# A change to a kernel

A Trainium2 kernel in raw Bass. Each change is traced through the code before it is run; then its result is given, and at the end why.

## The inputs

The reference program's inputs, by name, type and shape:

~~~text
x: float32 [3125, 128]
src: int32 [53125]
dst: int32 [53125]
edge_attr_128: float32 [53125, 128]
L0_gnn_W_fs: float32 [128, 64]
L0_gnn_b_fs: float32 [64]
L0_gnn_W_gn: float32 [128, 128]
L0_gnn_b_gn: float32 [128]
L0_gnn_W_gin: float32 [64, 128]
L0_gnn_b_gin: float32 [128]
L1_gnn_u: float32 [16, 128]
L1_gnn_W1: float32 [128, 512]
L1_gnn_b1: float32 [128]
L1_gnn_W2: float32 [128, 384]
L1_gnn_b2: float32 [128]
~~~

## The kernel

This version passes the check below. Parts that the changes do not touch are left out, as marked.

~~~python
import concourse.bass as bass
from concourse import mybir
from contextlib import ExitStack
N_NODES, N_EDGES, F, FE = 3125, 53125, 128, 64
P = 128
NT = -(-N_NODES // P)
NPAD = NT * P
TG = 4
GROUPS = [range(t, min(t + TG, NT)) for t in range(0, NT, TG)]
NG = len(GROUPS)
AHEAD = 2
LAG = 3
CH = 512
TPC = CH // P
RING = 4
RING2 = 8
NCH = -(-N_EDGES // (CH * RING2)) * RING2
EPAD = NCH * CH
HALF = EPAD // 2
NCH1 = NCH // 2
EC = EPAD // P
TPG = TPC - 1
NSPLIT = 3
QUARTERS = [range(NT * n // RING, NT * (n + 1) // RING) for n in range(RING)]
NHOT = NCH // RING - 1
HC = EC // NCH1
PAIR = 2
XTRA = NCH1 // RING - 1
XK = 1
XJ = TPG - 1
EPS = 1e-5
DST_PAD = NPAD
WARM_UP = (36, 24)
MID = 2048
SKIP = 1 << 17
def gnn_program(nc, x, src1, src_hot1, src2, src_hot2, dst, edge_t, w_fs, b_fs, w_gn, b_gn, w_gin, b_gin, u, w1_t, b1,
                w2_t, b2, out):
    fp32, bf16, i32, u8 = mybir.dt.float32, mybir.dt.bfloat16, mybir.dt.int32, mybir.dt.uint8
    fp16 = mybir.dt.float16
    ALU = mybir.AluOpType
    ACT = mybir.ActivationFunctionType
    with ExitStack() as ctx:
        def sb(name, shape, dt=fp32):
            return ctx.enter_context(nc.sbuf_tensor(name, shape, dt))
        def sem(name):
            return ctx.enter_context(nc.semaphore(name))
        def sems(name, n):
            return [sem(f"{name}{i}") for i in range(n)]
        p_tab = nc.dram_tensor("p_tab", (NPAD, FE), fp32).ap()
        b_tab = nc.dram_tensor("b_tab", (NPAD, F), fp32).ap()
        same_dram = nc.dram_tensor("same_dram", (1, EPAD), u8).ap()
        max_rows = nc.dram_tensor("max_rows", (HALF, 2 * FE), fp32).ap()
        seed_rows = nc.dram_tensor("seed_rows", (EPAD, F), fp32).ap()
        sum_rows = nc.dram_tensor("sum_rows", (EPAD, F), fp32).ap()
# ... lines 55 to 86 left out
        res = agg2_t[:, 1, :, :, :]
        node_wide = agg2_t[:, :, :, :, :].rearrange("p a k t e -> p (a k t e)").bitcast(fp16)[:, 0:NT * P]
        node_wide = node_wide.rearrange("p (t e) -> p t e", t=NT)
        agg2_t = agg2_t[:, 0, :, :, :]
# ... lines 91 to 105 left out
        sizes = [2 * NT * NSPLIT * FE, 2 * 2 * NT * 2 * P, 4 * NT * FE, 2 * NT * P]
        ends = [sum(sizes[:n + 1]) for n in range(len(sizes))]
        parts, hot_src, rest, hot_x = (same2[:, e - n:e].bitcast(dt)
                                       for e, n, dt in zip(ends, sizes, (bf16, bf16, fp32, bf16)))
        hot_x = hot_x.rearrange("p (t e) -> p t e", t=NT)
        parts = parts.rearrange("p (t c) -> p t c", t=NT)
        hot_src = hot_src.rearrange("p (k t h e) -> p k t h e", k=2, t=NT, h=2)
        rest = rest.rearrange("p (t f) -> p t f", t=NT)
        src_i = sb("src_i", [P, NCH1, 2], i32)
        src_m = sb("src_m", [P, 2, 2], fp16)
        row_parts = sb("row_parts", [P, 2, NSPLIT, 2, FE], bf16)
        row_parts2 = row_parts[:, 0, :, :, :].rearrange("p s h f -> p s (h f)")
        src_x = sb("src_x", [P, XTRA], i32)
        src_mx = sb("src_mx", [P, 1], fp16)
        src_wx = sb("src_wx", [P, P], fp16)
        x_low = sb("x_low", [P, FE])
        src_i2 = sb("src_i2", [P, NHOT], i32)
        src_m2 = sb("src_m2", [P, 1], fp16)
        hot_lo = sb("hot_lo", [P, 2, HC // PAIR, P, PAIR], bf16)
        hot_hi = sb("hot_hi", [P, 2, HC // PAIR, NT, PAIR], bf16)
        ones = sb("ones", [P, P])
        upto = sb("upto", [P, NT])
        before = sb("before", [P, NT])
        seg_begin = sb("seg_begin", [P, NT])
        seg_end = sb("seg_end", [P, NT])
        seg_count = sb("seg_count", [P, NT])
        empty = sb("empty", [P, NT])
# ... lines 133 to 144 left out
        rows = sb("rows", [P, RING2, TPC, F])
        edges = sb("edges", [P, RING, CH])
        dst_now, dst_before, dst_hi_i, dst_lo_i = (edges[:, k, 0:EC].bitcast(i32) for k in range(RING))
        seeds = sb("seeds", [P, RING, TPC, F])
        zeros = seeds[:, 0:2, :, :].rearrange("p k r f -> p (k r f)")
        fill = sb("fill", [P, 2, CH])
        msg = sb("msg", [P, 2, CH])
        scan = sb("scan", [P, 2, CH])
        back = sb("back", [P, RING, CH])
        ps = [ctx.enter_context(nc.psum_tensor(f"ps{i}", [P, 2 * CH], fp32)) for i in range(4)]
        bank = [ps[i // 2][:, (i % 2) * CH:(i % 2 + 1) * CH] for i in range(8)]
        hist = bank[4][:, 0:NT]
        seg_ps = bank[4][:, P:P + 2 * NT]
        row_psx = bank[7][:, 0:NSPLIT * FE]
        src_psx = bank[6][:, P:P + P // 2].bitcast(fp16)
        bias_ps = bank[5][:, 0:2 * F]
        src_ps2 = bank[6][:, 0:P // 2].bitcast(fp16)
        row_ps2 = bank[7][:, 0:NSPLIT * F]
        row_ps = bank[5][:, 0:2 * NSPLIT * FE]
        src_ps = bank[6][:, 0:P].bitcast(fp16).rearrange("p (h e) -> p h e", h=2)
        x_loaded = sems("x_loaded", NG)
        w0_loaded = sem("w0_loaded")
        w12_loaded = sem("w12_loaded")
        dst_loaded = sem("dst_loaded")
        mid_loaded = sem("mid_loaded")
# ... lines 170 to 201 left out
        node_wide_ready = sem("node_wide_ready")
        idents_ready = sem("idents_ready")
        src_loaded = sem("src_loaded")
        hi_made = sem("hi_made")
        rest_made = sem("rest_made")
        mid_made = sem("mid_made")
        parts_ready = sem("parts_ready")
        staged = sem("staged")
        spread = sem("spread")
        hot_src_ready = sem("hot_src_ready")
        row_made = sem("row_made")
        staged_x = sem("staged_x")
        copied_x = sem("copied_x")
        hotx_ready = sem("hotx_ready")
        quarterx_done = sem("quarterx_done")
        x_half = sem("x_half")
        x_summed = sem("x_summed")
        row_split = sem("row_split")
        b_hi_made = sem("b_hi_made")
        b_rest_made = sem("b_rest_made")
        b_mid_made = sem("b_mid_made")
        b_parts_ready = sem("b_parts_ready")
        staged2 = sem("staged2")
        spread2 = sem("spread2")
        hot2_ready = sem("hot2_ready")
# ... lines 227 to 275 left out
        def gathers1(k, n):
            return (2 * TPG - 1) * n + 1 if k == XK else 2 * TPG * n
        def gathers2(k):
            return (TPC - 1, int(k == 0)) if k % RING == 0 else (TPC, 0)
        @block.sync
        def _(sp):
            x_v = x.rearrange("(t p) f -> p t f", p=P)
            def load_row(to, row, done):
                sp.dma_start(to, row.unsqueeze(0).to_broadcast([P, to.shape[-1]])).then_inc(done, 16)
            for q, g in enumerate(GROUPS):
                sp.dma_start(xs[:, g.start:g.stop, :], x_v[:, g.start:g.stop, :]).then_inc(x_loaded[q], 16)
# ... lines 287 to 300 left out
            def feed1(i, k):
                g = RING * i + k
                if not isinstance(i, int):
                    sp.wait_ge(got1[k], 16 * gathers1(k, i))
                sp.dma_start(pick[:, k, 0:2 * TPG], src1[bass.ds(g, 1), :, :].rearrange("o p c -> (o p) c")
                             ).then_inc(pick1_loaded[k], 16)
            def zero1(i, k):
                g = RING * i + k
                sp.dma_start(seed_blocks[bass.ds(g, 1), :, :].rearrange("o p c -> (o p) c"), zeros[:, :]
                             ).then_inc(zeroed, 16)
# ... lines 311 to 315 left out
            for q, g in enumerate(GROUPS):
                sp.wait_ge(p_relued, q + 1)
                sp.dma_start(p_v[:, g.start:g.stop, :], p_out[:, g.start:g.stop, :]).then_inc(p_stored, 16)
            sp.dma_start(mid_i[:, :], dst[0:1, HALF:HALF + 1].to_broadcast([P, 1])).then_inc(mid_loaded, 16)
            load_row(bias_g2[:, 0, :], b_gn, w12_loaded)
            load_row(bias_g2[:, 1, :], b_gin, w12_loaded)
# ... lines 322 to 339 left out
            for k in range(RING):
                sp.wait_ge(stored1[k], 16 * (NCH1 // RING))
            sp.dma_start(carry[:, :], max_rows[HALF - 1:HALF, 0:FE].to_broadcast([P, FE])).then_inc(carry_loaded, 16)
            b_v = b_tab.rearrange("(t p) f -> p t f", p=P)
            sp.wait_ge(row_made, NCH1)
            sp.wait_ge(quarterx_done, RING * XTRA)
            piece = EPAD // NG // P * P
            for q, g in enumerate(GROUPS):
                e0, e1 = q * piece, (q + 1) * piece if q + 1 < NG else EPAD
                sp.wait_ge(agg_got[q], 16 * len(g))
                sp.dma_start(same2[:, e0:e1], same_dram[0:1, e0:e1].to_broadcast([P, e1 - e0])).then_inc(same2_loaded, 16)
                sp.wait_ge(b_ready, q + 1)
                sp.dma_start(b_v[:, g.start:g.stop, :], ab[:, g.start:g.stop, F:2 * F]).then_inc(b_stored, 16)
            seed_chunks = seed_rows.rearrange("(c p r) f -> c p (r f)", p=P, r=TPC)
            def pick2(i, k):
                c = RING2 * i + k
                if not isinstance(i, int):
                    each, more = gathers2(k)
                    sp.wait_ge(got2[k], 16 * (each * i + more))
                elif k < RING:
                    sp.wait_ge(got1[k], 16 * gathers1(k, NCH1 // RING))
                sp.dma_start(pick[:, k, 0:TPC], src2[bass.ds(c, 1), :, :].rearrange("o p c -> (o p) c")
                             ).then_inc(pick2_loaded[k], 16)
# ... lines 363 to 452 left out
            def gather2(i, k):
                c = RING2 * i + k
                pool.wait_ge(pick2_loaded[k], 16 * i + 16)
                if not isinstance(i, int):
                    pool.wait_ge(summed, c - RING2 + 1)
                pool.sem_inc(turn, 1)
                each, more = gathers2(k)
                for j in range(each + more if isinstance(i, int) else each):
                    nc.gpsimd.indirect_dma_start(
                        out=rows[:, k, j, :], out_offset=None, in_=b_tab[:, :],
                        in_offset=bass.IndirectOffsetOnAxis(ap=pick[:, k, j:j + 1], axis=0),
                    ).then_inc(got2[k], 16)
# ... lines 465 to 478 left out
        def _(act):
            def norm_std(q, phase):
                n, g = phase * NG + q, GROUPS[q]
                act.wait_ge(var_done, n + 1)
                nc.scalar.activation(std[:, g.start:g.stop], mv[:, g.start:g.stop, 1], ACT.Sqrt,
                                     bias=eps[:, 0:1]).then_inc(std_done, 1)
            def relu_ht(q, phase):
                n, g = phase * NG + q, GROUPS[q]
                act.wait_ge(ht_made, n + 1)
                nc.scalar.activation(ht[:, g.start:g.stop, :].rearrange("p t f -> p (t f)"),
                                     bank[n % 2][:, 0:len(g) * P], ACT.Relu).then_inc(ht_ready, 1)
            act.wait_ge(dve_consts, 1)
            nc.scalar.activation(std[:, 0:1], eps[:, 0:1], ACT.Sqrt).then_inc(act_warm, 1)
# ... lines 492 to 506 left out
            def store1(i, k):
                g = RING * i + k
                act.wait_ge(back1, g + 1)
                if not (isinstance(i, int) and i == 0):
                    act.wait_ge(stored1[k], 16 * i)
                nc.scalar.copy(back[:, k, :], bank[2 + k % 2]).then_inc(copied1, 1)
                act.wait_ge(copied1, g + 1)
                act.dma_start(max_chunks[bass.ds(g, 1), :, :].rearrange("o p c -> (o p) c"), back[:, k, :]
                              ).then_inc(stored1[k], 16)
            def split_row(i, k):
                g = RING * i + k
                act.wait_ge(row_made, g + 1)
                if not (isinstance(i, int) and g < 2):
                    act.wait_ge(rows_t, g - 1)
                nc.scalar.copy(row_parts[:, k % 2, :, :, :],
                               row_ps.rearrange("p (h s f) -> p s h f", h=2, s=NSPLIT)).then_inc(row_split, 1)
# ... lines 523 to 534 left out
            def copy_agg1(q):
                m = len(GROUPS[q])
                act.wait_ge(agg1_turned, q + 1)
                if q >= 2:
                    act.wait_ge(gin_done, q - 1)
                nc.scalar.copy(agg1_t[:, q % 2, 0:m, :].rearrange("p t f -> p (t f)"), bank[2][0:FE, 0:m * P]
                               ).then_inc(agg1_t_ready, 1)
# ... lines 542 to 544 left out
            for q, g in enumerate(GROUPS):
# ... lines 546 to 549 left out
                nc.scalar.copy(ab[:, g.start:g.stop, F:2 * F],
                               bank[6][:, 0:len(g) * F].rearrange("p (t f) -> p t f", f=F)).then_inc(b_ready, 1)
                if q + AHEAD < NG:
                    norm_std(q + AHEAD, 1)
            sum_chunks = sum_rows.rearrange("(c p r) f -> c p (r f)", p=P, r=TPC)
            def relu2(i, k):
                c = RING2 * i + k
                act.wait_ge(pre_ready, c + 1)
                nc.scalar.activation(msg[:, k % 2, :], msg[:, k % 2, :], ACT.Relu).then_inc(relued, 1)
            def store2(i, k):
                c, k4 = RING2 * i + k, k % RING
                act.wait_ge(back2, c + 1)
                if not (isinstance(i, int) and c < RING):
                    act.wait_ge(stored2[k4], 32 * i + 16 * (k // RING))
                nc.scalar.copy(back[:, k4, :], bank[4 + k % 2]).then_inc(copied2, 1)
                act.wait_ge(copied2, c + 1)
                act.dma_start(sum_chunks[bass.ds(c, 1), :, :].rearrange("o p c -> (o p) c"), back[:, k4, :]
                              ).then_inc(stored2[k4], 16)
            def split_row2(i, k):
                pe_rows = 2 * i + k // RING
                act.wait_ge(quarter_done, RING * (pe_rows + 1))
                if not (isinstance(i, int) and i == 0):
                    act.wait_ge(summed, RING * pe_rows + 1)
                nc.scalar.copy(row_parts2.rearrange("p s f -> p (s f)"), row_ps2).then_inc(row2_split, 1)
            def finish2(i, k, last=False):
                if k % RING == RING - 1 and not (last and k >= RING):
                    split_row2(i, k)
                relu2(i, k)
                if not (isinstance(i, int) and i == 0 and k == 0):
                    store2(i if k else i - 1, (k - 1) % RING2)
# ... lines 580 to 583 left out
            for q, g in enumerate(GROUPS):
                act.wait_ge(b_rest_made, q + 1)
                nc.scalar.copy(b_parts[:, g.start:g.stop, F:2 * F], h[:, q % 2, 0:len(g), :]).then_inc(b_mid_made, 1)
            for k in range(RING2):
                finish2(0, k)
# ... lines 589 to 602 left out
        def _(dve):
# ... lines 604 to 606 left out
            dve.wait_ge(iota_ready, 1)
            nc.vector.tensor_scalar(node_m[:, :], node_i[:, :], MID, None, ALU.subtract).then_inc(node_m_ready, 1)
            def norm_stats(q, phase):
                n, g = phase * NG + q, GROUPS[q]
                for t in g:
                    last = nc.vector.bn_stats(stats[:, t, :], xs[:, t, :])
                last.then_inc(stats_done, 1)
                dve.wait_ge(stats_done, n + 1)
                for t in g:
                    last = nc.vector.bn_aggr(mv[:, t, :], stats[:, t, :])
                last.then_inc(var_done, 1)
            def norm_scale(q, phase):
                n, g = phase * NG + q, GROUPS[q]
                g0, g1 = g.start, g.stop
                dve.wait_ge(std_done, n + 1)
                nc.vector.reciprocal(rstd[:, g0:g1], std[:, g0:g1]).then_inc(rstd_done, 1)
                dve.wait_ge(rstd_done, n + 1)
                nc.vector.scalar_tensor_tensor(out=shift[:, g0:g1], in0=mv[:, g0:g1, 0], scalar=-1.0,
                                               in1=rstd[:, g0:g1], op0=ALU.mult, op1=ALU.mult
                                               ).then_inc(norm_ready, 1)
            def make_p(q):
                g = GROUPS[q]
                m = len(g)
                dve.wait_ge(p_made, q + 1)
                nc.vector.tensor_tensor(p_out[:, g.start:g.stop, :],
                                        bank[2 + q % LAG][:, 0:m * FE].rearrange("p (t f) -> p t f", f=FE),
                                        bias_p[:, :].unsqueeze(1).to_broadcast([P, m, FE]), ALU.add).then_inc(p_pre, 1)
                dve.wait_ge(p_pre, q + 1)
                nc.vector.tensor_scalar_max(p_out[:, g.start:g.stop, :], p_out[:, g.start:g.stop, :], 0.0
                                            ).then_inc(p_relued, 1)
# ... lines 637 to 659 left out
            nc.vector.tensor_copy(ident_h[:, :], ident[:, :]).then_inc(idents_ready, 1)
            def stage(i, k):
                g = RING * i + k
                if not (isinstance(i, int) and g < 2):
                    dve.wait_ge(spread, g - 1)
                nc.vector.tensor_scalar(src_m[:, k % 2, :], src_i[:, bass.ds(g, 1), :].rearrange("p o h -> p (o h)"),
                                        MID, None, ALU.subtract).then_inc(staged, 1)
            def hots(i, k):
                g = RING * i + k
                dve.wait_ge(spread, g + 1)
                if not (isinstance(i, int) and g < 2):
                    dve.wait_ge(row_made, g - 1)
                nc.vector.tensor_tensor(hot_src[:, k % 2, :, :, :],
                                        src_ps.unsqueeze(1).to_broadcast([P, NT, 2, P]),
                                        node_wide[:, :, :].unsqueeze(2).to_broadcast([P, NT, 2, P]), ALU.is_equal
                                        ).then_inc(hot_src_ready, 1)
            def stage_x(n):
                if not (isinstance(n, int) and n == 0):
                    dve.wait_ge(spread, RING * n - 2)
                nc.vector.tensor_scalar(src_mx[:, :], src_x[:, bass.ds(n, 1)], MID, None, ALU.subtract
                                        ).then_inc(staged_x, 1)
            def copy_x(n):
                dve.wait_ge(spread, RING * n + 2 if not (isinstance(n, int) and n == 0) else 1)
                if not (isinstance(n, int) and n == 0):
                    dve.wait_ge(hotx_ready, RING * n)
                nc.vector.tensor_copy(src_wx[:, :], src_psx).then_inc(copied_x, 1)
            def hots_x(n, k):
                g = QUARTERS[k]
                dve.wait_ge(copied_x, n + 1)
                if not (isinstance(n, int) and n == 0):
                    dve.wait_ge(quarterx_done, RING * (n - 1) + k + 1)
                nc.vector.tensor_tensor(hot_x[:, g.start:g.stop, :],
                                        src_wx[:, :].unsqueeze(1).to_broadcast([P, len(g), P]),
                                        node_wide[:, g.start:g.stop, :], ALU.is_equal).then_inc(hotx_ready, 1)
            def add_x(n):
                dve.wait_ge(quarterx_done, RING * (n + 1))
                nc.vector.tensor_copy(x_low[:, :], row_psx[:, 2 * FE:]).then_inc(x_half, 1)
                dve.wait_ge(x_half, 2 * n + 1)
                nc.vector.tensor_tensor(x_low[:, :], row_psx[:, FE:2 * FE], x_low[:, :], ALU.add).then_inc(x_half, 1)
                dve.wait_ge(x_half, 2 * n + 2)
                dve.wait_ge(rows_t, RING * n + XK + 1)
                nc.vector.tensor_tensor(rows[:, XK, XJ, FE:], row_psx[:, 0:FE], x_low[:, :], ALU.add
                                        ).then_inc(x_summed, 1)
            dve.wait_ge(src_loaded, 48)
            stage(0, 0)
            stage(0, 1)
            stage_x(0)
            dve.wait_ge(node_wide_ready, 1)
            hots(0, 0)
            copy_x(0)
            dve.wait_ge(hi_made, 1)
            nc.vector.tensor_tensor(rest[:, :, :], p_out[:, :, :], parts[:, :, 0:FE], ALU.subtract).then_inc(rest_made, 1)
            for q, g in enumerate(GROUPS):
                dve.wait_ge(g_made, q + 1)
                dve.wait_ge(h_ready, q + 1)
                nc.vector.tensor_tensor(xs[:, g.start:g.stop, :], xs[:, g.start:g.stop, :],
                                        bank[q % 2][:, 0:len(g) * F].rearrange("p (t f) -> p t f", f=F), ALU.add
                                        ).then_inc(x0_added, 1)
                if q == NG // 2:
                    dve.wait_ge(mid_made, 1)
                    nc.vector.tensor_tensor(parts[:, :, 2 * FE:], rest[:, :, :], parts[:, :, FE:2 * FE], ALU.subtract
                                            ).then_inc(parts_ready, 1)
            nc.vector.tensor_scalar(dst_hi_i[:, :], dst_now[:, :], 7, None, ALU.arith_shift_right)
            nc.vector.tensor_scalar(dst_lo_i[:, :], dst_now[:, :], P - 1, None, ALU.bitwise_and).then_inc(split_dst, 1)
            dve.wait_ge(split_dst, 1)
            nc.vector.tensor_copy(dst_hi[:, :], dst_hi_i[:, :])
            nc.vector.tensor_copy(dst_lo[:, :], dst_lo_i[:, :])
            dve.wait_ge(iota_ready, 1)
            nc.vector.tensor_copy(iota_bf[:, :, :], iota_i[:, :].unsqueeze(2).to_broadcast([P, P, PAIR]))
            nc.vector.tensor_copy(node_f[:, :], node_i[:, :])
            dve.wait_ge(mid_loaded, 16)
            nc.vector.tensor_copy(mid_f[:, :], mid_i[:, :]).then_inc(split_dst, 1)
            dve.wait_ge(split_dst, 2)
            nc.vector.tensor_scalar(is_mid[:, :], node_f[:, :], mid_f[:, 0:1], None, ALU.is_equal)
            dve.wait_ge(w12_loaded, 16 * 8)
            nc.vector.tensor_copy(u0_wide[:, :], u0[:, 0:1].to_broadcast([P, P])).then_inc(u0_ready, 1)
            nc.vector.tensor_tensor(bias_g[:, :], bias_g2[:, 0, :], bias_g2[:, 1, :], ALU.add).then_inc(bias_ready, 1)
            dve.wait_ge(bias_made, 1)
            nc.vector.tensor_tensor(bias_a[:, :], bias_ps[:, 0:F], bias_12[:, 0, :], ALU.add)
            nc.vector.tensor_tensor(bias_y[:, :], bias_ps[:, F:], bias_12[:, 1, :], ALU.add).then_inc(bias_ready, 1)
            def scan1(i, k):
                g = RING * i + k
                peeled = isinstance(i, int) and i == 0
                if not peeled or k >= 2:
                    dve.wait_ge(hist_added, g - 1)
                sets = HC // PAIR
                nc.vector.tensor_tensor(hot_hi[:, k % 2, :, :, :],
                                        dst_hi[:, bass.ds(HC * g, HC)].rearrange("p (s o c) -> p s o c", s=sets, o=1)
                                        .to_broadcast([P, sets, NT, PAIR]),
                                        iota_bf[:, 0:NT, :].unsqueeze(1).to_broadcast([P, sets, NT, PAIR]),
                                        ALU.is_equal)
                nc.vector.tensor_tensor(hot_lo[:, k % 2, :, :, :],
                                        dst_lo[:, bass.ds(HC * g, HC)].rearrange("p (s o c) -> p s o c", s=sets, o=1)
                                        .to_broadcast([P, sets, P, PAIR]),
                                        iota_bf[:, :, :].unsqueeze(1).to_broadcast([P, sets, P, PAIR]),
                                        ALU.is_equal).then_inc(hot_ready, 1)
                if not peeled or k > 0:
                    dve.wait_ge(scanned1, g)
                if not peeled or k >= 2:
                    dve.wait_ge(back1, g - 1)
                dve.wait_ge(rows_t, g + 1)
                nc.vector.tensor_tensor_scan(scan[:, k % 2, :], same1[:, bass.ds(CH * g, CH)], bank[k % 2],
                                             scan[:, (k + 1) % 2, CH - 1:CH], ALU.mult, ALU.max
                                             ).then_inc(scanned1, 1)
            dve.wait_ge(same1_loaded, 32)
            stage(0, 2)
            hots(0, 1)
            hots_x(0, 0)
            stage(0, 3)
            def work1(i, k, builds=True, ahead=True):
                scan1(i, k)
                if k == 0 and not (isinstance(i, int) and i == 0):
                    add_x(i - 1)
                if ahead or k + 2 < RING:
                    hots(i + (k + 2) // RING, (k + 2) % RING)
                if k == RING - 1 and builds and ahead:
                    copy_x(i + 1)
                if (builds and ahead) or (ahead and k + 1 < RING):
                    hots_x(i + (k + 1) // RING, (k + 1) % RING)
                if k == 1 and builds and ahead:
                    stage_x(i + 1)
                if ahead:
                    stage(i + 1, k)
            for k in range(RING):
                work1(0, k)
            with dve.Fori(1, NCH1 // RING - 2) as i:
                for k in range(RING):
                    work1(i, k)
            for k in range(RING):
                work1(NCH1 // RING - 2, k, builds=False)
            for k in range(RING):
                work1(NCH1 // RING - 1, k, builds=False, ahead=False)
            step = [0]
            def link(ins):
                step[0] += 1
                ins.then_inc(seg_step, 1)
                dve.wait_ge(seg_step, step[0])
            dve.wait_ge(hist_done, 1)
            link(nc.vector.tensor_copy(seg_count[:, :], hist))
            dve.wait_ge(seg_moved, 1)
            link(nc.vector.tensor_tensor_scan(upto[:, :], zeros_bf[:, 0:NT], seg_ps[:, NT:], 0.0, ALU.add, ALU.add))
            link(nc.vector.tensor_tensor(before[:, :], upto[:, :], seg_ps[:, NT:], ALU.subtract))
            link(nc.vector.tensor_tensor(seg_begin[:, :], before[:, :], seg_ps[:, 0:NT], ALU.add))
            link(nc.vector.tensor_tensor(seg_end[:, :], seg_begin[:, :], seg_count[:, :], ALU.add))
            nc.vector.tensor_scalar(empty[:, :], seg_count[:, :], 0.0, None, ALU.is_equal)
            nc.vector.tensor_scalar(filled[:, :], seg_count[:, :], 0.0, None, ALU.is_gt)
            link(nc.vector.tensor_scalar(last_f[:, :], seg_end[:, :], -1.0, 0.0, ALU.add, ALU.max))
            link(nc.vector.tensor_scalar(upper[:, :], last_f[:, :], float(HALF), float(1 - EPAD), ALU.is_ge, ALU.mult))
            link(nc.vector.scalar_tensor_tensor(out=max_at_f[:, :], in0=last_f[:, :], scalar=2.0, in1=upper[:, :],
# ... lines 809 to 815 left out
            dve.wait_ge(carry_loaded, 16)
            link(nc.vector.tensor_tensor(carried[:, :, :], carry[:, :].unsqueeze(1).to_broadcast([P, NT, FE]),
                                         is_mid[:, :].unsqueeze(2).to_broadcast([P, NT, FE]), ALU.mult))
            dve.wait_ge(bias_ready, 2)
            dve.wait_ge(x0_added, NG)
            nc.vector.tensor_tensor(xs[:, :, :], xs[:, :, :], bias_g[:, :].unsqueeze(1).to_broadcast([P, NT, F]),
                                    ALU.add).then_inc(bias_ready, 1)
            nstep = [0]
            def nlink(ins):
                nstep[0] += 1
                ins.then_inc(node_step, 1)
                dve.wait_ge(node_step, nstep[0])
            def clean_agg1(q):
                g0, g1 = GROUPS[q].start, GROUPS[q].stop
                dve.wait_ge(agg_got[q], 16 * (g1 - g0))
                nlink(nc.vector.tensor_tensor(agg1[:, g0:g1, :], agg1[:, g0:g1, :],
                                              filled[:, g0:g1].unsqueeze(2).to_broadcast([P, g1 - g0, FE]), ALU.mult))
                nc.vector.tensor_tensor(agg1[:, g0:g1, :], agg1[:, g0:g1, :], carried[:, g0:g1, :], ALU.max
                                        ).then_inc(agg1_ready, 1)
            def add_gin(q):
                g0, g1 = GROUPS[q].start, GROUPS[q].stop
                dve.wait_ge(gin_done, q + 1)
                nc.vector.tensor_tensor(xs[:, g0:g1, :], xs[:, g0:g1, :],
                                        bank[3][:, 0:(g1 - g0) * F].rearrange("p (t f) -> p t f", f=F), ALU.add
                                        ).then_inc(x1_ready, 1)
                dve.wait_ge(x1_ready, q + 1)
            def norm(q):
                n = NG + q
                norm_scale(q, 1)
                dve.wait_ge(norm_ready, n + 1)
                dve.wait_ge(ht_made, n - 1)
                for j, t in enumerate(GROUPS[q]):
                    last = nc.vector.tensor_scalar(h[:, n % 2, j, :], xs[:, t, :], rstd[:, t:t + 1], shift[:, t:t + 1],
                                                   ALU.mult, ALU.add)
                last.then_inc(h_ready, 1)
# ... lines 851 to 870 left out
            def fill2(i, k):
                c = RING2 * i + k
                peeled = isinstance(i, int) and i == 0
                dve.wait_ge(seeds_t, c + 1)
                if not peeled or k > 0:
                    dve.wait_ge(filled2, c)
                nc.vector.tensor_tensor_scan(fill[:, k % 2, :], same2[:, bass.ds(CH * c, CH)], bank[k % 2],
                                             fill[:, (k + 1) % 2, CH - 1:CH], ALU.mult, ALU.add
                                             ).then_inc(filled2, 1)
            def join2(i, k):
                c = RING2 * i + k
                peeled = isinstance(i, int) and i == 0
                dve.wait_ge(summed, c + 1)
                dve.wait_ge(filled2, c + 1)
                if not peeled or k >= 2:
                    dve.wait_ge(scanned2, c - 1)
                nc.vector.tensor_tensor(msg[:, k % 2, :], fill[:, k % 2, :], bank[2 + k % 2], ALU.add
                                        ).then_inc(pre_ready, 1)
            def scan2(i, k):
                c = RING2 * i + k
                peeled = isinstance(i, int) and i == 0
                dve.wait_ge(relued, c + 1)
                if not peeled or k > 0:
                    dve.wait_ge(scanned2, c)
                if not peeled or k >= 2:
                    dve.wait_ge(back2, c - 1)
                nc.vector.tensor_tensor_scan(scan[:, k % 2, :], same2[:, bass.ds(CH * c, CH)], msg[:, k % 2, :],
                                             scan[:, (k + 1) % 2, CH - 1:CH], ALU.mult, ALU.add
                                             ).then_inc(scanned2, 1)
            def stage2(n):
                if not (isinstance(n, int) and n == 0):
                    dve.wait_ge(spread2, n)
                nc.vector.tensor_scalar(src_m2[:, :], src_i2[:, bass.ds(n, 1)], MID, None, ALU.subtract
                                        ).then_inc(staged2, 1)
            def hots2(i, k):
                c, g = RING2 * i + k, QUARTERS[k % RING]
                dve.wait_ge(spread2, 2 * i + k // RING + 1)
                if not (isinstance(i, int) and c < RING):
                    dve.wait_ge(quarter_done, c - RING + 1)
                nc.vector.tensor_tensor(hot_src2[:, g.start:g.stop, :],
                                        src_ps2.unsqueeze(1).to_broadcast([P, len(g), P]),
                                        node_wide[:, g.start:g.stop, :], ALU.is_equal).then_inc(hot2_ready, 1)
            def work2(i, k, last=False):
                fill2(i, k)
                if not (isinstance(i, int) and i == 0 and k == 0):
                    scan2(i if k else i - 1, (k - 1) % RING2)
                join2(i, k)
                if not (last and k + 2 >= RING):
                    hots2(i + (k + 2) // RING2, (k + 2) % RING2)
                if k % RING == 0 and not last:
                    stage2(2 * i + k // RING + 1)
            stage2(0)
            for q in range(NG + 1):
# ... lines 924 to 932 left out
                if q > 0:
                    g0, g1 = GROUPS[q - 1].start, GROUPS[q - 1].stop
                    dve.wait_ge(b_mid_made, q)
                    dve.wait_ge(b_rest_made, min(q + 1, NG))
                    nc.vector.tensor_tensor(b_parts[:, g0:g1, 2 * F:3 * F], h[:, (q - 1) % 2, 0:g1 - g0, :],
                                            b_parts[:, g0:g1, F:2 * F], ALU.subtract).then_inc(b_parts_ready, 1)
# ... lines 939 to 949 left out
            def clean_agg2(q):
                g0, g1 = GROUPS[q].start, GROUPS[q].stop
                dve.wait_ge(agg_got[q], 32 * (g1 - g0))
                nc.vector.tensor_tensor(agg2[:, g0:g1, 0:F], agg2[:, g0:g1, 0:F],
                                        filled[:, g0:g1].unsqueeze(2).to_broadcast([P, g1 - g0, F]), ALU.mult
                                        ).then_inc(agg2_ready, 1)
            clean_agg2(0)
            for q in range(NG):
# ... lines 958 to 962 left out
                nc.vector.tensor_tensor(res[:, q % 2, 0:m, :],
                                        bank[q][:, 0:m * F].rearrange("p (t f) -> p t f", f=F),
                                        bias_y[:, :].unsqueeze(1).to_broadcast([P, m, F]), ALU.add).then_inc(out_pre, 1)
                dve.wait_ge(out_pre, q + 1)
                nc.vector.scalar_tensor_tensor(out=xs[:, g0:g1, :].rearrange("p t f -> p (t f)"),
                                               in0=res[:, q % 2, 0:m, :].rearrange("p t f -> p (t f)"), scalar=0.0,
                                               in1=xs[:, g0:g1, :].rearrange("p t f -> p (t f)"),
                                               op0=ALU.max, op1=ALU.add).then_inc(out_ready, 1)
        @block.tensor
        def _(pe):
            def turn_h(q, phase):
                n = phase * NG + q
                pe.wait_ge(h_ready, n + 1)
                if n >= 2:
                    pe.wait_ge(ht_ready, n - 1)
                for j in range(len(GROUPS[q])):
                    last = nc.tensor.transpose(bank[n % 2][:, j * P:(j + 1) * P], h[:, n % 2, j, :], ident[:, :])
                last.then_inc(ht_made, 1)
            def times(to, q, weights, made, stop=True):
                w = weights.shape[-1]
                for j, t in enumerate(GROUPS[q]):
                    last = nc.tensor.matmul(to[:, j * w:(j + 1) * w], ht[:, t, :], weights, start=True, stop=stop)
                last.then_inc(made, 1)
            def warm_up(n):
                for _ in range(n):
                    nc.tensor.matmul(bank[7][:, 0:P], zeros_bf[:, :], zeros_bf[:, :], start=True, stop=True)
# ... lines 989 to 993 left out
            for q in range(NG):
                if q + 1 < NG:
                    turn_h(q + 1, 0)
                pe.wait_ge(ht_ready, q + 1)
                if q >= LAG:
                    pe.wait_ge(p_pre, q - LAG + 1)
                times(bank[2 + q % LAG], q, w0[:, 0:FE], p_made)
            def spread_src(i, k, x=None):
                g = RING * i + k
                pe.wait_ge(staged, g + 1)
                if not (isinstance(i, int) and g == 0):
                    pe.wait_ge(hot_src_ready, g)
                if k == 2 and not (isinstance(i, int) and i == XTRA):
                    pe.wait_ge(copied_x, i + 1)
                for half in range(2):
                    last = nc.tensor.transpose(src_ps[:, half, :],
                                               src_m[:, k % 2, half:half + 1].to_broadcast([P, P]), ident_h[:, :])
                if x is not None:
                    pe.wait_ge(staged_x, x + 1)
                    last = nc.tensor.transpose(src_psx, src_mx[:, 0:1].to_broadcast([P, P]), ident_h[:, :])
                last.then_inc(spread, 1)
            def quarter_x(n, k):
                pe.wait_ge(hotx_ready, RING * n + k + 1)
                if k == 0 and not (isinstance(n, int) and n == 0):
                    pe.wait_ge(x_summed, n)
                for t in QUARTERS[k]:
                    last = nc.tensor.matmul(row_psx, hot_x[:, t, :], parts[:, t, :], start=(t == 0), stop=(t == NT - 1))
                last.then_inc(quarterx_done, 1)
            pe.wait_ge(idents_ready, 1)
            spread_src(0, 0, x=0)
            for q in range(NG):
                if q >= 2:
# ... lines 1026 to 1031 left out
            def make_rows(i, k):
                g = RING * i + k
                pe.wait_ge(hot_src_ready, g + 1)
                if not (isinstance(i, int) and g < 1):
                    pe.wait_ge(row_split, g)
                for half in range(2):
                    for t in range(NT):
                        last = nc.tensor.matmul(row_ps[:, half * NSPLIT * FE:(half + 1) * NSPLIT * FE],
                                                hot_src[:, k % 2, t, half, :], parts[:, t, :],
                                                start=(t == 0), stop=(t == NT - 1))
                last.then_inc(row_made, 1)
            def turn1(i, k, builds=True, ahead=True):
                g = RING * i + k
                peeled = isinstance(i, int) and i == 0
                pe.wait_ge(got1[k], 16 * gathers1(k, i + 1))
                if k == XK and not peeled:
                    pe.wait_ge(x_summed, i)
                if not peeled or k >= 2:
                    pe.wait_ge(scanned1, g - 1)
                for j in range(TPG):
                    nc.tensor.transpose(bank[k % 2][:, j * P:(j + 1) * P], rows[:, k, j, :], ident[:, :])
                pe.wait_ge(row_split, g + 1)
                for s in range(NSPLIT):
                    last = nc.tensor.matmul(bank[k % 2][:, TPG * P:], row_parts[:, k % 2, s, :, :].rearrange("p h f -> p (h f)"),
                                            ident_bf[:, :], start=(s == 0), stop=(s == NSPLIT - 1))
                last.then_inc(rows_t, 1)
                pe.wait_ge(hot_ready, g + 1)
                for j in range(HC):
                    last = nc.tensor.matmul(hist, hot_lo[:, k % 2, j // PAIR, :, j % PAIR],
                                            hot_hi[:, k % 2, j // PAIR, :, j % PAIR], start=False, stop=False)
                last.then_inc(hist_added, 1)
                if ahead or k + 1 < RING:
                    make_rows(i + (k + 1) // RING, (k + 1) % RING)
                if ahead:
                    quarter_x(i, k)
                if ahead or k + 3 < RING:
                    spread_src(i + (k + 3) // RING, (k + 3) % RING,
                               x=i + 1 if k == 2 and builds and ahead else None)
                pe.wait_ge(scanned1, g + 1)
                if not peeled or k >= 2:
                    pe.wait_ge(copied1, g - 1)
                for j in range(TPC):
                    last = nc.tensor.transpose(bank[2 + k % 2][:, j * P:(j + 1) * P], scan[:, k % 2, j::TPC],
                                               ident[:, :])
                last.then_inc(back1, 1)
            pe.wait_ge(x0_added, NG)
            pe.wait_ge(parts_ready, 1)
            pe.wait_ge(bias_ready, 2)
            pe.wait_ge(copied_x, 1)
            spread_src(0, 1)
            make_rows(0, 0)
            spread_src(0, 2)
            for k in range(RING):
                turn1(0, k)
            with pe.Fori(1, NCH1 // RING - 2) as i:
                for k in range(RING):
                    turn1(i, k)
            for k in range(RING):
                turn1(NCH1 // RING - 2, k, builds=False)
            for k in range(RING):
                turn1(NCH1 // RING - 1, k, builds=False, ahead=False)
            nc.tensor.matmul(hist, zeros_bf[:, :], zeros_bf[:, 0:NT], start=False, stop=True).then_inc(hist_done, 1)
            pe.wait_ge(seg_step, 1)
            nc.tensor.matmul(seg_ps[:, 0:NT], below[:, :], seg_count[:, :], start=True, stop=True)
            nc.tensor.matmul(seg_ps[:, NT:], ones[:, :], seg_count[:, :], start=True, stop=True).then_inc(seg_moved, 1)
            pe.wait_ge(copied1, NCH1)
            pe.wait_ge(bias_ready, 2)
            def turn_agg1(q):
                pe.wait_ge(agg1_ready, q + 1)
                if q > 0:
                    pe.wait_ge(agg1_t_ready, q)
                for j, t in enumerate(GROUPS[q]):
                    last = nc.tensor.transpose(bank[2][0:FE, j * P:(j + 1) * P], agg1[:, t, :], ident[:, :])
                last.then_inc(agg1_turned, 1)
            def gin(q):
                pe.wait_ge(agg1_t_ready, q + 1)
                if q > 0:
                    pe.wait_ge(x1_ready, q)
                for j in range(len(GROUPS[q])):
                    last = nc.tensor.matmul(bank[3][:, j * F:(j + 1) * F], agg1_t[:, q % 2, j, :], wgin[:, :],
                                            start=True, stop=True)
                last.then_inc(gin_done, 1)
# ... lines 1114 to 1156 left out
            def back_2(i, k):
                c = RING2 * i + k
                peeled = isinstance(i, int) and i == 0
                pe.wait_ge(scanned2, c + 1)
                if not peeled or k >= 2:
                    pe.wait_ge(copied2, c - 1)
                for j in range(TPC):
                    last = nc.tensor.transpose(bank[4 + k % 2][:, j * P:(j + 1) * P], scan[:, k % 2, j::TPC],
                                               ident[:, :])
                last.then_inc(back2, 1)
            def spread2_src(n):
                pe.wait_ge(staged2, n + 1)
                if not (isinstance(n, int) and n == 0):
                    pe.wait_ge(hot2_ready, RING * n)
                nc.tensor.transpose(src_ps2, src_m2[:, 0:1].to_broadcast([P, P]), ident_h[:, :]).then_inc(spread2, 1)
            def quarter2(i, k):
                c = RING2 * i + k
                pe.wait_ge(hot2_ready, c + 1)
                if k % RING == 0 and not (isinstance(i, int) and c == 0):
                    pe.wait_ge(row2_split, 2 * i + k // RING)
                for t in QUARTERS[k % RING]:
                    last = nc.tensor.matmul(row_ps2, hot_src2[:, t, :], b_parts[:, t, 0:NSPLIT * F],
                                            start=(t == 0), stop=(t == NT - 1))
                last.then_inc(quarter_done, 1)
            def work2(i, k, last=False):
                front2(i, k)
                if k % RING == 2 and not last:
                    spread2_src(2 * i + k // RING + 1)
                if not (last and k >= RING):
                    quarter2(i, k)
                if not (isinstance(i, int) and i == 0 and k == 0):
                    back_2(i if k else i - 1, (k - 1) % RING2)
# ... lines 1189 to 1204 left out
            def turn_agg2(q):
                pe.wait_ge(agg2_ready, q + 1)
                if q > 0:
                    pe.wait_ge(agg2_t_ready, q)
                for j, t in enumerate(GROUPS[q]):
                    last = nc.tensor.transpose(bank[7][:, j * P:(j + 1) * P], agg2[:, t, 0:F], ident[:, :])
                last.then_inc(agg2_turned, 1)
# ... lines 1212 to 1218 left out
def kernel(x, src, dst, edge_attr_128, L0_gnn_W_fs, L0_gnn_b_fs, L0_gnn_W_gn, L0_gnn_b_gn, L0_gnn_W_gin,
# ... lines 1220 to 1240 left out
    ins = [nc.dram_tensor(name, a.shape, mybir.dt.from_np(a.dtype), kind="ExternalInput").ap()
           for name, a in arrays.items()]
    out = nc.dram_tensor("out", (N_NODES, F), mybir.dt.float32, kind="ExternalOutput").ap()
# ... lines 1244 to 1247 left out
~~~

## The check

Each version is built for the chip and then run in the instruction-level simulator with its race detector on. The run must end, and the outputs must be finite and agree with the reference within bounds. A version can fail by a data race, a semaphore race, a deadlock, NaN or inf, wrong values, a read of memory that it has not written, or a refusal by the build. The simulator fills memory that was never written with NaN and refuses most reads of bytes that still belong to an earlier tile.

## Change 1, to the kernel above

~~~diff
--- before.py
+++ after.py
@@ -117,7 +117,6 @@
         row_parts2 = row_parts[:, 0, :, :, :].rearrange("p s h f -> p s (h f)")
         src_x = sb("src_x", [P, XTRA], i32)
         src_mx = sb("src_mx", [P, 1], fp16)
-        src_wx = sb("src_wx", [P, P], fp16)
         x_low = sb("x_low", [P, FE])
         src_i2 = sb("src_i2", [P, NHOT], i32)
         src_m2 = sb("src_m2", [P, 1], fp16)
@@ -154,7 +153,7 @@
         ps = [ctx.enter_context(nc.psum_tensor(f"ps{i}", [P, 2 * CH], fp32)) for i in range(4)]
         bank = [ps[i // 2][:, (i % 2) * CH:(i % 2 + 1) * CH] for i in range(8)]
         hist = bank[4][:, 0:NT]
-        seg_ps = bank[4][:, P:P + 2 * NT]
+        seg_ps = bank[4][:, 2 * P:2 * P + 2 * NT]
         row_psx = bank[7][:, 0:NSPLIT * FE]
         src_psx = bank[6][:, P:P + P // 2].bitcast(fp16)
         bias_ps = bank[5][:, 0:2 * F]
@@ -211,7 +210,6 @@
         hot_src_ready = sem("hot_src_ready")
         row_made = sem("row_made")
         staged_x = sem("staged_x")
-        copied_x = sem("copied_x")
         hotx_ready = sem("hotx_ready")
         quarterx_done = sem("quarterx_done")
         x_half = sem("x_half")
@@ -675,21 +673,16 @@
                                         ).then_inc(hot_src_ready, 1)
             def stage_x(n):
                 if not (isinstance(n, int) and n == 0):
-                    dve.wait_ge(spread, RING * n - 2)
+                    dve.wait_ge(spread, RING * n - 2 if not (isinstance(n, int) and n == 1) else 1)
                 nc.vector.tensor_scalar(src_mx[:, :], src_x[:, bass.ds(n, 1)], MID, None, ALU.subtract
                                         ).then_inc(staged_x, 1)
-            def copy_x(n):
-                dve.wait_ge(spread, RING * n + 2 if not (isinstance(n, int) and n == 0) else 1)
-                if not (isinstance(n, int) and n == 0):
-                    dve.wait_ge(hotx_ready, RING * n)
-                nc.vector.tensor_copy(src_wx[:, :], src_psx).then_inc(copied_x, 1)
             def hots_x(n, k):
                 g = QUARTERS[k]
-                dve.wait_ge(copied_x, n + 1)
+                dve.wait_ge(spread, RING * n + 2 if not (isinstance(n, int) and n == 0) else 1)
                 if not (isinstance(n, int) and n == 0):
                     dve.wait_ge(quarterx_done, RING * (n - 1) + k + 1)
                 nc.vector.tensor_tensor(hot_x[:, g.start:g.stop, :],
-                                        src_wx[:, :].unsqueeze(1).to_broadcast([P, len(g), P]),
+                                        src_psx.unsqueeze(1).to_broadcast([P, len(g), P]),
                                         node_wide[:, g.start:g.stop, :], ALU.is_equal).then_inc(hotx_ready, 1)
             def add_x(n):
                 dve.wait_ge(quarterx_done, RING * (n + 1))
@@ -706,7 +699,6 @@
             stage_x(0)
             dve.wait_ge(node_wide_ready, 1)
             hots(0, 0)
-            copy_x(0)
             dve.wait_ge(hi_made, 1)
             nc.vector.tensor_tensor(rest[:, :, :], p_out[:, :, :], parts[:, :, 0:FE], ALU.subtract).then_inc(rest_made, 1)
             for q, g in enumerate(GROUPS):
@@ -762,24 +754,21 @@
                                              scan[:, (k + 1) % 2, CH - 1:CH], ALU.mult, ALU.max
                                              ).then_inc(scanned1, 1)
             dve.wait_ge(same1_loaded, 32)
+            hots_x(0, 0)
+            hots(0, 1)
             stage(0, 2)
-            hots(0, 1)
-            hots_x(0, 0)
-            stage(0, 3)
             def work1(i, k, builds=True, ahead=True):
                 scan1(i, k)
                 if k == 0 and not (isinstance(i, int) and i == 0):
                     add_x(i - 1)
                 if ahead or k + 2 < RING:
                     hots(i + (k + 2) // RING, (k + 2) % RING)
-                if k == RING - 1 and builds and ahead:
-                    copy_x(i + 1)
                 if (builds and ahead) or (ahead and k + 1 < RING):
                     hots_x(i + (k + 1) // RING, (k + 1) % RING)
                 if k == 1 and builds and ahead:
                     stage_x(i + 1)
-                if ahead:
-                    stage(i + 1, k)
+                if ahead or k + 3 < RING:
+                    stage(i + (k + 3) // RING, (k + 3) % RING)
             for k in range(RING):
                 work1(0, k)
             with dve.Fori(1, NCH1 // RING - 2) as i:
@@ -1003,8 +992,10 @@
                 pe.wait_ge(staged, g + 1)
                 if not (isinstance(i, int) and g == 0):
                     pe.wait_ge(hot_src_ready, g)
-                if k == 2 and not (isinstance(i, int) and i == XTRA):
-                    pe.wait_ge(copied_x, i + 1)
+                if not isinstance(i, int):
+                    pe.wait_ge(hotx_ready, g - 1)
+                elif g > 1:
+                    pe.wait_ge(hotx_ready, min(g - 1, RING * XTRA))
                 for half in range(2):
                     last = nc.tensor.transpose(src_ps[:, half, :],
                                                src_m[:, k % 2, half:half + 1].to_broadcast([P, P]), ident_h[:, :])
@@ -1055,6 +1046,9 @@
                     last = nc.tensor.matmul(bank[k % 2][:, TPG * P:], row_parts[:, k % 2, s, :, :].rearrange("p h f -> p (h f)"),
                                             ident_bf[:, :], start=(s == 0), stop=(s == NSPLIT - 1))
                 last.then_inc(rows_t, 1)
+                if ahead or k + 2 < RING:
+                    spread_src(i + (k + 2) // RING, (k + 2) % RING,
+                               x=i + 1 if k == RING - 1 and builds and ahead else None)
                 pe.wait_ge(hot_ready, g + 1)
                 for j in range(HC):
                     last = nc.tensor.matmul(hist, hot_lo[:, k % 2, j // PAIR, :, j % PAIR],
@@ -1064,9 +1058,6 @@
                     make_rows(i + (k + 1) // RING, (k + 1) % RING)
                 if ahead:
                     quarter_x(i, k)
-                if ahead or k + 3 < RING:
-                    spread_src(i + (k + 3) // RING, (k + 3) % RING,
-                               x=i + 1 if k == 2 and builds and ahead else None)
                 pe.wait_ge(scanned1, g + 1)
                 if not peeled or k >= 2:
                     pe.wait_ge(copied1, g - 1)
@@ -1077,10 +1068,8 @@
             pe.wait_ge(x0_added, NG)
             pe.wait_ge(parts_ready, 1)
             pe.wait_ge(bias_ready, 2)
-            pe.wait_ge(copied_x, 1)
             spread_src(0, 1)
             make_rows(0, 0)
-            spread_src(0, 2)
             for k in range(RING):
                 turn1(0, k)
             with pe.Fori(1, NCH1 // RING - 2) as i:
~~~

### Trace

1. Hunks in order. (a) `src_wx` is deleted. (b) `seg_ps` moves in `bank[4]` from columns 128..177 to 256..305. (c) Semaphore `copied_x` is deleted. (d) `stage_x` waits `spread >= 1` for n == 1, `copy_x` goes, and `hots_x` waits on `spread` and reads `src_psx` (bank 6) directly. (e) The call `copy_x(0)` goes. (f) The DVE preamble becomes `hots_x(0, 0)`, `hots(0, 1)`, `stage(0, 2)`, and `work1` stages chunk g+3. (g) `spread_src` waits on `hotx_ready` in place of `copied_x`. (h) `turn1` issues `spread_src` for g+2 after `rows_t`, with the x transpose at k == 3. (i) The old call for g+3 goes. (j) PE's preamble loses `pe.wait_ge(copied_x, 1)` and `spread_src(0, 2)`.

2. Constants. NCH = 104, NCH1 = 52, NCH1 // RING = 13, XTRA = 12, NT = 25, HC = 8. There are 48 `hots_x` calls. `src_ps` is bank 6, fp32 columns 0..127, and `src_psx` is bank 6, columns 128..191. Both span all 128 partitions, so they share the bank in every quadrant.

3. `seg_ps`: columns 256..305 lie inside the 512 of the bank, away from `hist` at 0..24. The `start=True` matmuls clear bits over the bank, but the `hist` group ended before, and the data stay. `seg_ps` is read under the same name. Nothing breaks.

4. Operand of `hots_x`: one PSUM input (`src_psx`, fp16), the other in SBUF, output in SBUF. The PSUM page allows reads at element alignment and one PSUM tensor input per VectorE instruction. Legal.

5. Is any use of `copied_x` or `src_wx` left? The printed `hots_x`, `spread_src`, PE preamble and DVE preamble have all lost theirs. None shows.

6. Staging. DVE's `stage(g)` must precede PE's `spread_src(g)`. Chunks 0 and 1 come early, 2 in the preamble, and 3 in `work1(0, 0)`. In the last ring only k = 0 stages, chunk 51. PE's last spreads are 50 and 51, at k = 0 and 1. The counts agree. Overwriting `src_m[:, k % 2]` at g waits `spread >= g - 1`, so the spread of g-2 is finished.

7. x staging. The transpose for x = n now sits in spread 4n+1, issued at k == 3 of ring n-1. `stage_x(n)` overwrites `src_mx` and must follow the x transpose of n-1, which is in spread 4(n-1)+1, count 4n-2. The wait `RING * n - 2` is that count. For n = 1 the previous transpose was in spread 0, count 1. Both fit.

8. Progress, first trips. DVE's `hots_x(0,0)` needs spread 1, which PE issued early. `hots(1)` needs spread 2, from `spread_src(0, 1)`. `scan1(0)` needs `rows_t` 1. PE's `turn1(0)` then runs spread 2, needing `staged` 3, `hot_src_ready` 2 and `hotx_ready` 1, all given in DVE's preamble. `hot_ready` 1 comes in `scan1(0)` before its `rows_t` wait. `quarter_x(0)` needs `hotx_ready` 1. For `turn1(1)`, spread 3 needs `staged` 4, `hot_src_ready` 3 and `hotx_ready` 2, all from `work1(0, 0)`. No cycle appears.

9. Middle trip, g = 23 (i = 5, k = 3). PE's spread 25 carries x = 6 and waits `hotx_ready >= 24`. Calls 0..23 of `hots_x` are then done, so the old `src_psx` has no readers left. DVE's `hots_x(6, 0)` waits `spread >= 26`, that same instruction. Last trip: spread 49 waits min(48, 48), and call 47 is made in `work1(11, 2)`. Later spreads also wait 48. The end closes.

10. Bank 6 as a whole. The PSUM page says TensorE writing and VectorE reading one bank and quadrant together collide, even in disjoint columns. `hots_x` now reads bank 6 on every call, so each spread must wait for every earlier DVE read. For s >= 2, `hots(s)` runs in `work1` of s-2, after `hots_x` calls 0..s-2, count s-1. The wait `hotx_ready >= s-1` covers them, and the next call, s-1, follows `hots(s)`, which waits `spread >= s+1`. The steady state is guarded.

11. Does the same hold at s = 1? DVE's preamble issues `hots_x(0, 0)` and then `hots(0, 1)`, so one `hots_x` call precedes `hots(1)` and a count of 1 would be needed. In `spread_src(0, 1)`, g = 1: `elif g > 1` is false, so there is no `hotx_ready` wait. Its waits are `staged >= 2` and `hot_src_ready >= 1`, met by `stage(0, 1)` and `hots(0, 0)`, both earlier than `hots_x(0, 0)`.

12. Does another edge order the two? PE's preceding waits are `x0_added >= NG`, `parts_ready >= 1` and `bias_ready >= 2`. DVE gives all three before `dve.wait_ge(same1_loaded, 32)` and `hots_x(0, 0)`. In the opposite direction `hots_x(0, 0)` waits only `spread >= 1`, the count of spread 0. `same1_loaded` is a load's semaphore whose issue is left out; the printed PE `spread_src(0, 1)` increments only `spread`, and `hots(0, 1)`, the first wait for count 2, stands after `hots_x(0, 0)`. Neither direction is ordered.

13. What overlaps: PE transposes into bank 6 columns 0..127 while DVE streams bank 6 columns 128..191 over 6 x 128 elements per partition. The bytes are disjoint, so values would not differ by overwriting, but bank and quadrants coincide. The old code closed this with `copy_x(0)` and `pe.wait_ge(copied_x, 1)` before `spread_src(0, 1)`; both are gone.

14. Remaining place: `hot_x` reuse waits on `quarterx_done` for the matching quarter of the previous ring, unchanged. `add_x` reads bank 7 after `RING * (n + 1)` quarters, and the next quarter waits `x_summed`. Both hold.

15. Weighing. No deadlock, unwritten read or illegal operand shows. The one fault is the first-trip pair `spread_src(0, 1)` on PE against `hots_x(0, 0)` on DVE in bank 6, with no semaphore path either way. A race detector that treats a PSUM bank conflict as a race should report it. The remaining doubt is whether it judges disjoint columns of a bank by order or by actual overlap in time. The forecast is a data race.

Verdict before the run: it fails with a data race (chance of passing: 12 in 100).

### Result

The version failed with a data race.

~~~text
PsumBankConflict: PSUM bank conflict (core 0): PE WRITE(ps3) and the earlier DVE READ(ps3) both use PSUM bank 6, partitions 0-31, and nothing orders them: the earlier instruction is DVE instruction #111 and engine PE is only synchronized with DVE instructions through #110.
Prior Instruction I-1872 : DVE TensorTensor wait:S[spread]>=1 out=[dt.bfloat16@same2_set+20800:[[26624, 128], [1, 768]]] in=[dt.float16@ps3_set+256:[[2048, 128], [0, 6], [1, 128]], dt.float16@agg2_t_set:[[4096, 128], [1, 768]]] op=AluOpType.is_equal  update:S[hotx_ready]++1
Current Instruction I-3138 :  PE Matmult wait:S[hot_src_ready]>=1 out=[dt.float16@ps3_set:[[2048, 128], [1, 128]]] in=[dt.float16@ident_h_set:[[128, 128], [1, 128]], dt.float16@src_m_set+2:[[4, 128], [0, 128]]] start_tensor_calc=True stop_tensor_calc=True is_transpose=True tile_size=(128, 128) tile_position=(0, 0) 
~~~

## Trying a fix

Steps 11 to 13 found it: I-3138 is `spread_src(0, 1)`'s first transpose, waiting `hot_src_ready` 1; I-1872 is `hots_x(0, 0)`, DVE #111, one past #110. The moved call is the fault; placing it behind `hots(0, 1)`, which waits `spread` 2, supplies the order without another PE wait.

~~~diff
--- before.py
+++ after.py
@@ -755,6 +755,6 @@
                                              ).then_inc(scanned1, 1)
             dve.wait_ge(same1_loaded, 32)
+            hots(0, 1)
             hots_x(0, 0)
-            hots(0, 1)
             stage(0, 2)
             def work1(i, k, builds=True, ahead=True):
~~~

`hots(0, 1)` now makes DVE wait for both early spreads before `hots_x(0, 0)` reads bank 6, and spread 2 still waits `hotx_ready` 1 and `hot_src_ready` 2. PE needs nothing from `hots_x(0, 0)` to issue spread 1, so no cycle arises, and no count changes. Later chunks already use this order. What remains is a second conflict hidden by the first, perhaps in left-out lines; the recounted ends of the ring give little reason to expect one. Chance of passing: 88 in 100.

The patched version passed the check.

The run confirms that the first-trip conflict in bank 6 is gone and that no second fault shows in this check; the patched version was not run on a chip. The patch cures the fault and keeps the direct read of `src_psx`. It gives up one part of the change: `hots_x(0, 0)` before `hots(0, 1)`, so that read can no longer run before spread 1. A `hotx_ready` wait at g = 1 in `spread_src` is another place to mend; it would also make PE wait behind `same1_loaded`, whose issue is left out.

## Why change 1 failed

The rule comes from the PSUM page of the Trainium skill: two engines must not use one bank and quadrant at once, disjoint columns included. In the passing kernel `hots_x` read `src_wx` in SBUF, and `pe.wait_ge(copied_x, 1)` put `copy_x(0)` before the transpose. On a chip an overlap raises `PSUM_COLLISION` and can give wrong reads; whether these two overlap in time is not run.

The trace in hindsight. Steps 10 to 12 decided it: the steady-state count s-1, then s = 1 found with no wait under the changed preamble order, then no other edge. Recounted and holding: NCH1 = 52, 48 calls of `hots_x`, spread 25 waiting 24, and spread 49 waiting 48. Step 12 touched the left-out issue of `same1_loaded` but rested on the printed waits. The result settles step 15's doubt: the checker reports the bank conflict by missing order, although the columns are disjoint. With `hots(0, 1)` first, s = 1 follows the pattern of step 10, since no `hots_x` call precedes `hots(s)` and a count of 0 is enough. The patched version's pass agrees with steps 3 to 9, which found no other fault in this check.

To carry over. When a change drops an SBUF copy and lets VectorE read PSUM directly, recount for every TensorE write to that bank, the peeled first trips included, whether it is ordered against each VectorE read of the bank in the same quadrant, even in other columns. Where the preamble issues the reads in another order than the loop, the loop's counts may not carry over.
